# A change to a kernel

A Trainium2 kernel in raw Bass. Each change is traced through the code before it is run; then its result is given, and at the end why.

## The inputs

The reference program's inputs, by name, type and shape:

~~~text
L0_attn_a_x: float32 [2, 512, 256]
L0_attn_a_w_qkv: float32 [5120, 256]
L0_attn_a_w_o: float32 [256, 2048]
L0_attn_a_q_norm_w: float32 [128]
L0_attn_a_q_norm_b: float32 [128]
L0_attn_a_k_norm_w: float32 [128]
L0_attn_a_k_norm_b: float32 [128]
L0_attn_b_Wq: bfloat16 [256, 256]
L0_attn_b_bq: bfloat16 [256]
L0_attn_b_Wk: bfloat16 [256, 64]
L0_attn_b_bk: bfloat16 [64]
L0_attn_b_Wv: bfloat16 [256, 64]
L0_attn_b_bv: bfloat16 [64]
L0_attn_b_Wo: bfloat16 [256, 256]
L0_ffn_router_w: float32 [64, 256]
L0_ffn_router_bias: float32 [64]
L0_ffn_gate_w: float32 [64, 64, 256]
L0_ffn_up_w: float32 [64, 64, 256]
L0_ffn_down_w: float32 [64, 256, 64]
L0_ffn_sh_gate_w: float32 [2, 256, 256]
L0_ffn_sh_up_w: float32 [2, 256, 256]
L0_ffn_sh_down_w: float32 [2, 256, 256]
~~~

## The kernel

This version passes the check below. Parts that the changes do not touch are left out, as marked.

~~~python
from contextlib import ExitStack
import numpy as np
import concourse.bass as bass
from concourse import mybir
F32 = mybir.dt.float32
BF16 = mybir.dt.bfloat16
U32 = mybir.dt.uint32
ACT = mybir.ActivationFunctionType
ALU = mybir.AluOpType
AX = mybir.AxisListType.X
ds = bass.ds
P = 128
B, S, D = 2, 512, 256
N = B * S
NT = N // P
ST = S // P
KT = D // P
LN_EPS, HEAD_EPS = 1e-5, 1e-6
H, KV, HD = 16, 4, 128
REP = H // KV
QC, KC = REP * HD, HD
# ... lines 22 to 28 left out
PAD = 32
ROUNDS = B * BREP
JOBS = 6 * ROUNDS
BEHIND = 7
HALF_P = 5 * S
E, TOPK, F, CAP, SF = 64, 4, 64, 32, 512
SLOTS = E * CAP
EG = P // CAP
GROUPS = E // EG
LOW = 16896
# ... lines 39 to 46 stand in the diff
IN_BANK = [[3], [2, 0], [1]]
NB = len(IN_BANK)
IN_JOB = [[(3, 0)], [(2, 0), (0, 3 * P)], [(1, 0)]]
KEYS_IN_JOB = [[(0, 0)], [(1, 0), (3, 3 * P)], [(2, 0)]]
PART_AT = [0, 2 * S, 4 * S]
PART_OF = {0: (0, S, 0), 1: (1, S, 0), 3: (1, S, 3 * P), 2: (2, 2 * P, 0)}
TURNED_JOB = [(1, 1), (1, 2), (0, 0), (0, 1), (0, 2), (1, 0)]
STEPS = JOBS + 1
LAST_JOBS = [[(JOBS - 6, 6)], [(JOBS - 4, 0), (JOBS - 1, 2)], [(JOBS - 5, 6), (JOBS - 3, 4)], [(JOBS - 2, 0)]]
def program(nc, t, out):
    with ExitStack() as ctx:
        def sb(name, shape, dt=F32, stack=ctx):
            return stack.enter_context(nc.sbuf_tensor(name, shape, dt))
        def sem(name):
            return ctx.enter_context(nc.semaphore(name))
        ps = ctx.enter_context(nc.psum_tensor("ps", [P, 8, 512], F32))
        wide = ps[:, 4:7, :].rearrange("p a b -> p (a b)")
        x = sb("x_res", [P, NT, D])
        xn = sb("xn", [P, NT, D])
        xnT = sb("xnT", [P, KT, N])
# ... lines 67 to 103 left out
        wo = sb("w_o", [P, H, D], F32, in_a)
# ... lines 105 to 107 left out
        low = ExitStack()
# ... lines 109 to 111 left out
        hot0 = sb("hot0", [P, ST, TOPK, E], BF16, low)
# ... lines 113 to 133 left out
        front = (3 * ST * E + ST * TOPK * E // 2 + NT * E // 2 + PAIRS // 2 * E + PAIRS * E + PAIRS * GROUPS // 2 + 3 * PAIRS * GROUPS // 2
                 + NT * 16 + 9 * PAIRS + 4 * ST + 4 * GROUPS)
        sb("front_pad", [P, EARLY_SCRATCH - front], F32, low)
        hsh = sb("hsh", [P, FT, N], F32, low)
        xg = sb("xg", [P, GROUPS, D], F32, low)
        hot1 = sb("hot1", [P, ST, TOPK, E], BF16, low)
# ... lines 140 to 142 left out
        share = sb("share", [P, NT * TOPK], F32, low)
        xgT = sb("xgT", [P, 2, KT, P], F32, low)
        gact = sb("gact", [P, 2, F], F32, low)
        hg = sb("hg", [P, 2, 2, F], F32, low)
        hgT = sb("hgT", [P, 2, P], F32, low)
        low.close()
        ex, hot, in_group, id_rows = (ex0, ex1), (hot0, hot1), (in0, in1), (id0, id1)
        code = [codes[:, b] for b in range(B)]
# ... lines 151 to 161 stand in the diff
        bmT = sb("b_mT", [P, 2, S], F32, low)
        bv = sb("b_v", [P, B, ST, BKV, PAD], F32, low)
        boT = sb("b_oT", [P, S], F32, low)
        bqkv = sb("b_qkv", [P, 2, BCOLS], F32, low)
        bsn = sb("b_sn", [P, QK, BD], F32, low)
        brs = sb("b_rs", [P, ST, BKV], F32, low)
# ... lines 168 to 171 left out
        bo = xnT[:, 0].rearrange("p (n d) -> p n d", d=D)
        bwT = xnT[:, 1].rearrange("p (k s) -> p k s", s=S)
        sb("low_area", [P, LOW])
        wd = sb("w_down", [P, E // 2, D])
        wsg = sb("w_sgate", [P, KT, SF])
        wsu = sb("w_sup", [P, KT, SF])
        wsd = sb("w_sdown", [P, FT, D])
# ... lines 179 to 183 left out
        ids = sb("ids", [P, NT * TOPK, 3], BF16)
# ... lines 185 to 188 left out
        wob = sb("w_bo", [P, KT, D])
# ... lines 190 to 193 left out
        xn_dram = nc.dram_tensor("xn_rows", [N, D], F32).ap()
        z_dram = nc.dram_tensor("z_rows", [N * TOPK, D], F32).ap()
# ... lines 196 to 240 left out
        x_added = sem("x_added")
# ... lines 242 to 248 left out
        rows_ready = sem("rows_ready")
# ... lines 250 to 253 left out
        chosen_done = sem("chosen_done")
        pos_mm = sem("pos_mm")
        coded = sem("coded")
        id_mm = sem("id_mm")
        diag_made = sem("diag_made")
        sh_late = sem("sh_late")
# ... lines 260 to 266 stand in the diff
        xg_turned = sem("xg_turned")
        xgT_done = sem("xgT_done")
        gu_mm = sem("gu_mm")
        gact_done = sem("gact_done")
        hg_done = sem("hg_done")
        hg_turned = sem("hg_turned")
        hgT_done = sem("hgT_done")
# ... lines 274 to 280 stand in the diff
        b_pads = sem("b_pads")
        b_vpads = sem("b_vpads")
        b_mm = sem("b_mm")
        b_qkv = sem("b_qkv")
        b_cosp = sem("b_cosp")
        b_sinp = sem("b_sinp")
# ... lines 287 to 308 left out
        def steps(eng, body):
            first = LAG + 2
            for s in range(first):
                body(s, s)
            with eng.Fori(0, KV - 1) as i:
                for c in range(8):
                    body(i * 8 + (first + c), first + c, i)
            for s in range(first + 8 * (KV - 1), LAST):
# ... lines 317 to 323 stand in the diff
            return 4 if r < LAG and r % 2 == 1 else 0
        def first_of(v):
            return 4 * (v % 3 == 1)
        def group_of(r, i):
            return r // 8 if i is None else i + r // 8
        block = ctx.enter_context(nc.Block())
        @block.sync
        def _(sp):
            sp.dma_start(x[:, 0:ST, :], t["x"][0].rearrange("(n p) d -> p n d", p=P)).then_inc(ld_x[0], 16)
            sp.dma_start(ident[:], t["ident"]).then_inc(ld_id, 16)
            sp.dma_start(wq[:, 0], t["w_qkv"][0]).then_inc(ld_wq[0], 16)
            sp.dma_start(nvec[:], t["nvec"]).then_inc(ld_const, 16)
            sp.dma_start(cosf[:], t["cosf"]).then_inc(ld_const, 16)
            sp.dma_start(sinf[:], t["sinf"]).then_inc(ld_const, 16)
            sp.dma_start(x[:, ST:NT, :], t["x"][1].rearrange("(n p) d -> p n d", p=P)).then_inc(ld_x[1], 16)
            sp.dma_start(wg[:], t["w_gate"][0]).then_inc(ld_wg, 16)
            sp.dma_start(nbias[:], t["nbias"]).then_inc(ld_turn, 16)
            sp.dma_start(cosT[:], t["cosT"]).then_inc(ld_turn, 16)
            sp.dma_start(sinT[:], t["sinT"]).then_inc(ld_turn, 16)
            sp.dma_start(identb[:], t["identb"]).then_inc(ld_mask, 16)
            sp.dma_start(maskb[:], t["maskb"]).then_inc(ld_mask, 16)
            sp.dma_start(wq[:, 1], t["w_qkv"][1]).then_inc(ld_wq[1], 16)
            sp.dma_start(wo[:], t["w_o"]).then_inc(ld_wo, 16)
            for tile, name in ((wr, "w_router"), (rbias, "rbias"), (iota, "iota"), (iota_slot, "iota_slot"), (iota_group, "iota_group"),
                               (ids, "ids"), (unfilled, "unfilled"), (parity, "parity"), (tri, "tri"), (ones, "ones"),
                               (wsg, "w_sgate"), (wsu, "w_sup"), (wsd, "w_sdown")):
                sp.dma_start(tile[:], t[name]).then_inc(ld_sh, 16)
            sp.dma_start(z_dram.rearrange("(r p) d -> p r d", p=P),
                         t["nought"].unsqueeze(1).broadcast_to([P, NT * TOPK, D])).then_inc(cleared, 16)
            for g in range(2, KV):
                sp.wait_ge(gate_mm, 8 * (g - 1))
                sp.dma_start(wg[:], t["w_gate"][g - 1]).then_inc(ld_wg, 16)
                sp.wait_ge(kv_mm, 8 * (g - 1))
                sp.dma_start(wq[:, g % 2], t["w_qkv"][g]).then_inc(ld_wq[g % 2], 16)
            sp.wait_ge(gate_mm, 8 * (KV - 1))
            sp.dma_start(wg[:], t["w_gate"][KV - 1]).then_inc(ld_wg, 16)
            sp.wait_ge(oT_done, HEADS)
            sp.dma_start(wgu[:], t["w_gateup"]).then_inc(ld_gu, 16)
            sp.wait_ge(wo_mm, NT)
            sp.dma_start(wd[:], t["w_down"]).then_inc(ld_dn, 16)
            for tile, name in ((bb, "b_bias"), (bcos, "b_cos"), (bsin, "b_sin")):
                sp.dma_start(tile[:], t[name]).then_inc(ld_b, 16)
            def experts(l):
                if l > 0:
                    for g in range(GROUPS):
                        sp.wait_ge(xg_in[g], l * 16)
                for b in range(B):
                    sp.wait_ge(xn_ready, (2 * l + 1) * NT + (b + 1) * ST)
                    sp.dma_start(xn_dram[b * S:(b + 1) * S].rearrange("(n p) d -> p n d", p=P),
# ... lines 373 to 386 stand in the diff
            for n in range(0, NT, 2):
                sp.wait_ge(x_added, 3 * NT + n + 2)
                sp.dma_start(out.rearrange("b (n p) d -> p (b n) d", p=P)[:, n:n + 2], x[:, n:n + 2]).then_inc(stored, 16)
            sp.wait_ge(stored, NT // 2 * 16)
        @block.gpsimd
        def _(pool):
# ... lines 393 to 400 left out
            def step(s, r, i=None):
                if r == 1:
                    ln_power(0, 1)
                if 1 <= r <= TILES:
# ... lines 405 to 408 left out
                    pool.tensor_tensor(ma[:, 0:REP], nq[:, 0:REP], rotA[:, 0, n:n + 1].broadcast_to([P, REP, HD]),
                                       ALU.mult).then_inc(rotA_done, 1)
                    pool.tensor_tensor(ma[:, REP], nq[:, REP], rotA[:, 1, n], ALU.mult).then_inc(rotA_done, 1)
                if r < TILES:
# ... lines 413 to 415 left out
                    pool.tensor_tensor(hnm[:], hneg[:], hrs[:], ALU.mult).then_inc(head_rs, 1)
            steps(pool, step)
            def small_heads():
# ... lines 419 to 422 left out
                for m in range(NT):
                    pool.wait_ge(b_qkv, m + 1)
                    pool.tensor_tensor(bqk[:, m // ST, m % ST, :, 0:BD],
                                       bqkv[:, m % 2, 0:QW + KW].rearrange("p (h d) -> p h d", d=BD),
                                       bcos[:, m % ST:m % ST + 1].broadcast_to([P, QK, BD]), ALU.mult).then_inc(b_cosp, 1)
                    if m == 1:
                        pool.memset(bv[:, :, :, :, BD:PAD], 0.0).then_inc(b_vpads, 1)
                        pool.wait_ge(b_vpads, 1)
                        pool.memset(bv[:, :, :, :, BD], 1.0).then_inc(b_vpads, 1)
            def experts(l):
                for b in range(B):
                    ln_power(2 * l + 1, b)
                if l == 0:
# ... lines 436 to 448 stand in the diff
                        in_offset=bass.IndirectOffsetOnAxis(ap=token_of[:, g:g + 1], axis=0),
                        bounds_check=N - 1, oob_is_err=False).then_inc(xg_in[g], 16)
                pool.wait_ge(rows_ready, l + 1)
                pool.wait_ge(cleared, (l + 1) * 16)
                for g in range(GROUPS):
                    pool.wait_ge(yg_done, l * GROUPS + g + 1)
                    pool.indirect_dma_start(
                        out=z_dram, out_offset=bass.IndirectOffsetOnAxis(ap=row_of[:, g:g + 1], axis=0),
                        in_=xg[:, g], in_offset=None,
                        bounds_check=N * TOPK - 1, oob_is_err=False).then_inc(z_out, 16)
# ... lines 459 to 465 left out
        def _(act):
            def xnT_copies(r, banks=range(NT // 2)):
                for c in banks:
                    act.wait_ge(xn_turned, r * NT + 2 * c + 2)
                    nc.scalar.copy(xnT[:, :, c * 2 * P:(c + 1) * 2 * P].rearrange("p k (n q) -> p n k q", n=2),
# ... lines 471 to 479 left out
            def step(s, r, i=None):
                if r == 1:
                    xnT_copies(0, range(2, 4))
                if LAG < r < LAST:
                    act.wait_ge(p_turned, (s - LAG) * 3 - 2)
                    nc.scalar.copy(pT[:, 0:S], wide[:, 0:S]).then_inc(pT_done, 1)
                    act.wait_ge(p_turned, (s - LAG) * 3 - 1)
                    nc.scalar.copy(pT[:, S:2 * S], wide[:, S:2 * S]).then_inc(pT_done, 1)
                    act.wait_ge(p_turned, (s - LAG) * 3)
                    nc.scalar.copy(pT[:, 2 * S:WIDE], wide[:, 2 * S:WIDE]).then_inc(pT_done, 1)
                if 1 <= r <= TILES:
# ... lines 491 to 501 left out
                    nc.scalar.copy(vA[:, ((r - 1) // ST) % 2, (r - 1) % ST],
# ... lines 503 to 522 left out
            def small_heads():
                xnT_copies(2)
                def values(m):
                    act.wait_ge(b_qkv, m + 1)
                    nc.scalar.copy(bv[:, m // ST, m % ST, :, 0:BD],
                                   bqkv[:, m % 2, QW + KW:].rearrange("p (h d) -> p h d", d=BD)).then_inc(b_v, 1)
                def queries(r):
                    act.wait_ge(b_qturned, r + 1)
                    nc.scalar.copy(bqT[:, r % 2], ps[:, 4, :]).then_inc(b_qT, 1)
# ... lines 532 to 542 left out
                nc.scalar.copy(bkT[:, 0], ps[:, 5, :]).then_inc(b_kT, 1)
                queries(0)
                for v in range(STEPS):
# ... lines 546 to 548 left out
                    if c == 2:
# ... lines 550 to 552 left out
                        if r >= 2:
                            act.wait_ge(b_pv, r - 1)
                            nc.scalar.copy(boT[:], ps[:, 4, :]).then_inc(b_oT, 1)
                        if r == BREP + 2:
                            for k in range(KT):
                                act.wait_ge(b_wturned, k + 1)
                                nc.scalar.copy(bwT[:, k], ps[:, 6 + k, :]).then_inc(b_wT, 1)
                    if c == 5:
# ... lines 561 to 563 left out
                        nc.scalar.copy(bmT[:, r % 2], ps[:, 5, :]).then_inc(b_mT, 1)
                        if r == 2:
                            act.wait_ge(b_kturned, 2)
                            nc.scalar.copy(bkT[:, 1], ps[:, 7, :]).then_inc(b_kT, 1)
                done = JOBS - 6
                for k, jobs in enumerate(LAST_JOBS):
                    for u, bank in jobs:
                        done += 1
                        exponentials(u, done, bank)
                    if k == 0:
                        act.wait_ge(b_pv, ROUNDS - 1)
                        nc.scalar.copy(boT[:], ps[:, 4, :]).then_inc(b_oT, 1)
                act.wait_ge(b_pv, ROUNDS)
                nc.scalar.copy(boT[:], ps[:, 4, :]).then_inc(b_oT, 1)
                act.wait_ge(b_wturned, 3)
# ... lines 579 to 590 stand in the diff
                        nc.scalar.activation(ex[b][:, n], ps[:, ROUTE_BANK[b], n * E:(n + 1) * E], ACT.Exp,
# ... lines 592 to 606 stand in the diff
                        g, u = it, l * GROUPS + it
                        act.wait_ge(xg_turned, u + 1)
                        nc.scalar.copy(xgT[:, g % 2].rearrange("p k s -> p (k s)"),
                                       ps[:, g % 2, 0:KT * P]).then_inc(xgT_done, 1)
                    if 1 <= it <= GROUPS:
                        g, u = it - 1, l * GROUPS + it - 1
                        act.wait_ge(gu_mm, u + 1)
                        if g >= 2:
                            act.wait_ge(hg_done, 2 * u - 2)
                        nc.scalar.activation(gact[:, g % 2], ps[:, 2 + g % 2, 0:F], ACT.Silu).then_inc(gact_done, 1)
                    if it >= 2:
# ... lines 618 to 625 stand in the diff
        @block.vector
        def _(dve):
            def ln_tile(r, n):
                if r > 0:
                    dve.wait_ge(x_added, (r - 1) * NT + n + 1)
                dve.bn_stats(ln_st[:, n], x[:, n]).then_inc(ln_stats, 1)
            def ln_moments(r, b):
# ... lines 633 to 637 left out
                dve.tensor_scalar(ln_ve[:, at], ln_mv[:, at, 1], LN_EPS, None, ALU.add).then_inc(ln_var, 1)
            def ln_apply(r, b):
                dve.wait_ge(ln_rstd, 2 * r + b + 1)
                for n in range(b * ST, (b + 1) * ST):
                    dve.tensor_scalar(xn[:, n], x[:, n], ln_mv[:, n, 0:1], ln_rs[:, n:n + 1], ALU.subtract,
                                      ALU.mult).then_inc(xn_ready, 1)
# ... lines 644 to 651 left out
            for c, scale in enumerate((HD ** -0.5, 1.0)):
                for k, (table, into) in enumerate(((cosf, rotA), (sinf, rotB))):
                    dve.scalar_tensor_tensor(out=into[:, c], in0=table[:], scalar=scale,
                                             in1=nvec[:, 2 * c + k:2 * c + k + 1].broadcast_to([P, ST, HD]), op0=ALU.mult,
                                             op1=ALU.mult).then_inc(tab_made, 1)
            dve.wait_ge(ld_turn, 3 * 16)
            dve.tensor_scalar(nbias[:, 0:2], nbias[:, 0:2], HD ** -0.5, None, ALU.mult).then_inc(scaled, 1)
            def bias_tables():
                dve.wait_ge(swap_part, 2)
                dve.wait_ge(scaled, 1)
                for c in range(2):
                    dve.scalar_tensor_tensor(out=biasT[:, c], in0=cosT[:], scalar=nbias[:, 2 * c:2 * c + 1], in1=swapT[:, c],
                                             op0=ALU.mult, op1=ALU.add).then_inc(bias_made, 1)
            def add_output(n):
                dve.wait_ge(wo_mm, n + 1)
                dve.tensor_tensor(x[:, n], x[:, n], ps[:, OUT_BANK[n % len(OUT_BANK)], 0:D], ALU.add).then_inc(x_added, 1)
# ... lines 668 to 670 left out
            def step(s, r, i=None):
                J = REP + 1
                def rotated():
# ... lines 674 to 681 left out
                    dve.tensor_tensor(plain(mb[:, 0:REP]), swapped(nq[:, 0:REP]),
                                      plain(rotB[:, 0, n:n + 1]).broadcast_to([P, REP, 2, HD // 2]), ALU.mult).then_inc(rotB_done, 1)
                    dve.tensor_tensor(plain(mb[:, REP:J]), swapped(nq[:, REP:J]), plain(rotB[:, 1, n:n + 1]),
                                      ALU.mult).then_inc(rotB_done, 1)
                    dve.wait_ge(rotA_done, s * 2)
                    dve.wait_ge(rotB_done, s * 2)
                    dve.tensor_tensor(mb[:], ma[:], mb[:], ALU.add).then_inc(rope_done, 1)
# ... lines 689 to 694 left out
                def turned():
# ... lines 696 to 700 left out
                    dve.tensor_tensor(kT[:, st, n * P:(n + 1) * P], ps[:, 7, 0:P], biasT[:, 1, n * P:(n + 1) * P],
                                      ALU.add).then_inc(qkT_done, 1)
                    dve.tensor_tensor(qT[:, st, :, n * P:(n + 1) * P], ps[:, 3, :].rearrange("p (h q) -> p h q", h=REP),
                                      biasT[:, 0:1, n * P:(n + 1) * P].broadcast_to([P, REP, P]), ALU.add).then_inc(qkT_done, 1)
                def key_moments():
# ... lines 706 to 714 left out
                    dve.tensor_scalar(hve[:], hmv[:, :, 1], HEAD_EPS, None, ALU.add).then_inc(st_done, 1)
                    dve.tensor_scalar(hneg[:], hmv[:, :, 0], -1.0, None, ALU.mult).then_inc(st_done, 1)
# ... lines 717 to 738 left out
                if LAG <= r < LAST - 1:
# ... lines 740 to 744 left out
                    for i4 in range(ST):
                        at = SCORE_AT[i4]
                        dve.tensor_scalar(probs[:, at:at + (i4 + 1) * P], probs[:, at:at + (i4 + 1) * P],
                                          rinv[:, i4:i4 + 1], 0.5, ALU.mult, ALU.mult).then_inc(p_normed, 1)
                if r >= LAG + 1:
# ... lines 750 to 755 left out
                    dve.scalar_tensor_tensor(out=dst, in0=dst, scalar=1.0, in1=ps[:, 7, :], op0=ALU.add,
                                             op1=ALU.mult).then_inc(oT_done, 1)
# ... lines 758 to 766 left out
            def small_heads():
                dve.wait_ge(ld_b, 3 * 16)
                def biased(m, bank):
# ... lines 770 to 773 left out
                    dve.tensor_tensor(bqkv[:, m % 2], ps[:, bank, 0:BCOLS], bb[:], ALU.add).then_inc(b_qkv, 1)
# ... lines 775 to 777 left out
                    dve.tensor_tensor(bsn[:].rearrange("p h (u d) -> p h u d", u=2),
                                      bqkv[:, m % 2, 0:QW + KW].rearrange("p (h u d) -> p h u d", u=2, d=BD // 2)[:, :, ::-1],
                                      bsin[:, m % ST:m % ST + 1].rearrange("p o (u d) -> p o u d", u=2)
                                      .broadcast_to([P, QK, 2, BD // 2]), ALU.mult).then_inc(b_sinp, 1)
                def rotated(m):
# ... lines 783 to 785 left out
                    dve.tensor_tensor(at, at, bsn[:], ALU.add).then_inc(b_rot, 1)
# ... lines 787 to 795 left out
                def normalised(r, bank):
# ... lines 797 to 803 left out
                    dve.tensor_tensor(bo[:, :, j * BKV * BD:(j + 1) * BKV * BD].rearrange("p n (i d) -> p n i d", d=BD),
                                      heads[:, :, :, 0:BD], brs[:].unsqueeze(3).broadcast_to([P, ST, BKV, BD]),
                                      ALU.mult).then_inc(b_norm, 1)
# ... lines 807 to 809 left out
                for v in range(STEPS):
# ... lines 811 to 817 left out
                    if c == 2 and r == BREP + 3:
                        for k in range(2):
                            at = 2 * k
                            dve.wait_ge(b_wo, k + 1)
                            dve.tensor_tensor(x[:, at:at + 2], x[:, at:at + 2], ps[:, 6 + k, :].rearrange("p (n d) -> p n d", d=D),
                                              ALU.add).then_inc(x_added, 2)
# ... lines 824 to 833 left out
                for n in range(ST):
                    dve.wait_ge(b_wo, 2 + n + 1)
                    dve.tensor_tensor(x[:, ST + n], x[:, ST + n], ps[:, 2 + n, 0:D], ALU.add).then_inc(x_added, 1)
# ... lines 837 to 839 left out
            def link(op):
                nonlocal routed
                routed += 1
                op.then_inc(route, 1)
            def linked():
                dve.wait_ge(route, routed)
            def experts(l):
# ... lines 847 to 860 stand in the diff
                            ln_moments(2, n // ST)
                        if n == ST:
                            ln_apply(2, 0)
                        if n == NT - 1:
                            ln_apply(2, 1)
                def choose(b):
                    logits = ps[:, ROUTE_BANK[b], 0:ST * E].rearrange("p (n e) -> p n e", e=E)
                    dve.wait_ge(r_mm, 2 * l + b + 1)
                    dve.wait_ge(ex_done, (2 * l + b) * ST)
                    link(dve.tensor_tensor(lb[:], logits, rbias[:].unsqueeze(1).broadcast_to([P, ST, E]), ALU.add))
                    dve.tensor_reduce(negm[:], logits, AX, ALU.max, negate=True).then_inc(max_found, 1)
                    linked()
                    for n in range(ST):
                        link(dve.max(top[:, b * ST + n], lb[:, n]))
                    linked()
                    for n in range(ST):
                        link(dve.max_index(topi[:, b * ST + n], top[:, b * ST + n], lb[:, n]))
                    linked()
                    link(dve.tensor_copy(pairs(expert), topi[:, tiles(b), 0:TOPK]))
                    linked()
                    link(dve.tensor_tensor(hot[b][:], iota[:].unsqueeze(1).unsqueeze(1).broadcast_to([P, ST, TOPK, E]),
                                           pairs(expert).unsqueeze(3).broadcast_to([P, ST, TOPK, E]), ALU.is_equal))
                    linked()
                    link(dve.tensor_tensor(half_sum, hot[b][:, :, 0:2], hot[b][:, :, 2:4], ALU.add))
                    linked()
                    dve.tensor_tensor(chosen[:, tiles(b)], half_sum[:, :, 0], half_sum[:, :, 1], ALU.add).then_inc(chosen_done, 1)
                    link(dve.tensor_scalar(pairs(groupi), topi[:, tiles(b), 0:TOPK], 2, None, ALU.logical_shift_right))
                    link(dve.tensor_scalar(pairs(insidei), topi[:, tiles(b), 0:TOPK], 3, None, ALU.bitwise_and))
                    linked()
                    link(dve.tensor_copy(group[:], groupi[:]))
                    link(dve.tensor_scalar(code[b], insidei[:], float(CAP), None, ALU.mult))
                    linked()
                    link(dve.tensor_tensor(in_group[b][:], iota_group[:].unsqueeze(1).broadcast_to([P, PAIRS, GROUPS]),
                                           group[:].unsqueeze(2).broadcast_to([P, PAIRS, GROUPS]), ALU.is_equal))
                    linked()
                    link(dve.tensor_tensor(id_rows[b][:], in_group[b][:].unsqueeze(2).broadcast_to([P, PAIRS, 3, GROUPS]),
                                           ids[:, b * PAIRS:(b + 1) * PAIRS].unsqueeze(3).broadcast_to([P, PAIRS, 3, GROUPS]), ALU.mult))
                def find(b):
                    ahead = ps[:, ROUTE_BANK[b], ST * E:2 * ST * E].rearrange("p (n e) -> p n e", e=E)
                    dve.wait_ge(pos_mm, 2 * l + b + 1)
                    linked()
                    link(dve.tensor_tensor(prod[b].rearrange("p (n j) e -> p n j e", j=TOPK), hot[b][:],
                                           ahead.unsqueeze(2).broadcast_to([P, ST, TOPK, E]), ALU.mult))
                    linked()
                    link(dve.tensor_reduce(place[:], prod[b], AX, ALU.add))
                    linked()
                    link(dve.tensor_scalar(dropped[:], place[:], float(CAP), 1024.0, ALU.is_ge, ALU.mult))
                    link(dve.tensor_tensor(code[b], code[b], place[:], ALU.add))
                    linked()
                    link(dve.tensor_tensor(code[b], code[b], dropped[:], ALU.add))
                    linked()
                    for n in range(ST):
                        at = slice(n * TOPK, (n + 1) * TOPK)
                        dve.tensor_tensor(found[b][:, at], iota_slot[:].unsqueeze(1).broadcast_to([P, TOPK, P]),
                                          code[b][:, at].unsqueeze(2).broadcast_to([P, TOPK, P]), ALU.is_equal).then_inc(coded, 1)
                def shares_part(b, n):
                    linked()
                    link(dve.tensor_tensor(scratch[:].rearrange("p (n j) e -> p n j e", j=TOPK), hot[b][:, n:n + 2],
                                           ex[b][:, n:n + 2].unsqueeze(2).broadcast_to([P, 2, TOPK, E]), ALU.mult))
                    linked()
                    link(dve.tensor_reduce(score[:, n * TOPK:(n + 2) * TOPK], scratch[:], AX, ALU.add))
                def shares_end(b):
                    linked()
                    link(dve.tensor_reduce(total[:, 0], pairs(score), AX, ALU.add))
                    linked()
                    link(dve.reciprocal(total[:, 1], total[:, 0]))
                    linked()
                    link(dve.tensor_tensor(pairs(share[:, b * PAIRS:(b + 1) * PAIRS]), pairs(score),
                                           total[:, 1].unsqueeze(2).broadcast_to([P, ST, TOPK]), ALU.mult))
                def share_diagonals(n):
                    linked()
                    dve.tensor_tensor(share_diag[:, n], ident[:].unsqueeze(1).broadcast_to([P, ON_PE, P]),
                                      share[:, n * TOPK:n * TOPK + ON_PE].unsqueeze(2).broadcast_to([P, ON_PE, P]),
                                      ALU.mult).then_inc(diag_made, 1)
                def shares(b):
                    dve.wait_ge(ex_done, (2 * l + b + 1) * ST)
                    for n in range(0, ST, 2):
                        shares_part(b, n)
# ... lines 939 to 947 stand in the diff
                    add_output(4)
                    choose(0)
                    add_output(5)
                    find(0)
                    add_output(6)
                    shares(0)
# ... lines 954 to 964 left out
                table = ps[:, ID_BANK, 0:3 * GROUPS].rearrange("p (v g) -> p v g", g=GROUPS)
                dve.wait_ge(id_mm, l + 1)
                link(dve.tensor_copy(row_b[:], table[:, 2]))
                linked()
                link(dve.scalar_tensor_tensor(out=pair_row[:], in0=table[:, 1], scalar=float(P), in1=row_b[:],
                                              op0=ALU.mult, op1=ALU.add))
                linked()
# ... lines 972 to 979 stand in the diff
                        dve.wait_ge(gact_done, u + 1)
                        if g >= 2:
                            dve.wait_ge(hg_turned, u - 1)
                        for c in range(2):
                            dve.scalar_tensor_tensor(out=hg[:, g % 2, c], in0=gact[:, g % 2], scalar=parity[:, c:c + 1],
                                                     in1=ps[:, 2 + g % 2, F:2 * F], op0=ALU.mult, op1=ALU.mult).then_inc(hg_done, 1)
                    if it >= 3:
                        g, u = it - 3, l * GROUPS + it - 3
                        dve.wait_ge(dn_mm, u + 1)
                        dve.tensor_copy(xg[:, g], ps[:, 6 + g % 2, 0:D]).then_inc(yg_done, 1)
                    if it in (1, 2) and l > 0:
                        shares_part(0, 2 * it - 2)
                    if it == 3 and l > 0:
                        shares_end(0)
                    if it in (4, 5):
                        shares_part(1, 2 * it - 8)
                    if it == 6:
# ... lines 997 to 1007 stand in the diff
        @block.tensor
        def _(pe):
            def turn_xn(r, b):
                for n in range(b * ST, (b + 1) * ST):
                    pe.wait_ge(xn_ready, r * NT + n + 1)
                    for k in range(KT):
# ... lines 1014 to 1029 left out
            def project_out(n):
# ... lines 1031 to 1035 left out
                if n >= len(OUT_BANK):
                    pe.wait_ge(x_added, n - len(OUT_BANK) + 1)
                for h in range(H):
                    mm = pe.matmul(ps[:, OUT_BANK[n % len(OUT_BANK)], 0:D], oT[:, h, n // ST, (n % ST) * P:(n % ST + 1) * P],
# ... lines 1040 to 1049 left out
            def step(s, r, i=None):
# ... lines 1051 to 1096 left out
                def project_queries(s, r):
# ... lines 1098 to 1106 left out
                    elif r >= 2:
                        pe.wait_ge(norm_done, (s - 1) * J)
                    project(ps[:, first_bank(r), :], s, r, i, 0, QC).then_inc(q_mm, 1)
                def project_keys(s, r):
                    if r >= LAG:
                        pe.wait_ge(v_done, s)
                    elif r >= 2:
# ... lines 1114 to 1154 left out
            def small_heads():
# ... lines 1156 to 1170 left out
                def scores_of(v, n, at):
                    r, half, bank = v // 6, v % 6 // 3, first_of(v)
                    for u in range(2):
                        rows = slice((2 * half + u) * PAD, (2 * half + u + 1) * PAD)
                        pe.matmul(ps[:, bank + u, at:at + (n + 1) * P], bqT[rows, r % 2, n * P:(n + 1) * P],
                                  bkT[rows, r // BREP, 0:(n + 1) * P], start=True, stop=False)
# ... lines 1177 to 1180 left out
                def turned_of(w, bank, m, at):
                    r, half = w // 6, TURNED_JOB[w % 6][0]
                    for u in range(2):
                        rows = slice((2 * half + u) * PAD, (2 * half + u + 1) * PAD)
                        mm = pe.matmul(ps[:, bank + u, at:at + S - m * P], bkT[rows, r // BREP, m * P:(m + 1) * P],
                                       bmT[rows, r % 2, m * P:S], start=True, stop=False)
# ... lines 1187 to 1191 left out
                def banks_free(v):
# ... lines 1193 to 1200 left out
                    elif c == 4:
# ... lines 1202 to 1207 left out
                        if r == BREP + 3:
                            pe.wait_ge(x_added, 2 * NT + ST)
                    elif v > 0:
# ... lines 1211 to 1245 left out
                def out_small(n, bank, at):
                    for k in range(KT):
                        mm = pe.matmul(ps[:, bank, at:at + D], bwT[:, k, n * P:(n + 1) * P], wob[:, k],
# ... lines 1249 to 1274 left out
                for v in range(STEPS):
# ... lines 1276 to 1283 left out
                    if c == 2:
# ... lines 1285 to 1296 left out
                        if r == BREP + 3:
                            pe.wait_ge(b_wT, 2)
                            for k in range(2):
                                out_small(2 * k, 6 + k, 0)
                                out_small(2 * k + 1, 6 + k, D).then_inc(b_wo, 1)
# ... lines 1302 to 1338 left out
            def experts(l):
                def router(b):
                    pe.wait_ge(xnT_ready, (2 * l + 1) * NT // 2 + (b + 1) * ST // 2)
                    for n in range(ST):
                        for k in range(KT):
                            mm = pe.matmul(ps[:, ROUTE_BANK[b], n * E:(n + 1) * E],
# ... lines 1345 to 1347 left out
                def positions(b):
                    pe.wait_ge(chosen_done, 2 * l + b + 1)
                    pe.wait_ge(ex_done, (2 * l + b + 1) * ST)
                    at, mine = ps[:, ROUTE_BANK[b], ST * E:2 * ST * E], chosen[:, b * ST:(b + 1) * ST]
# ... lines 1352 to 1360 left out
                def slot_ids(b):
                    at = ps[:, ID_BANK, 0:3 * GROUPS]
                    if b == 0:
                        pe.matmul(at, identb[:], unfilled[:], start=True, stop=False)
                    for n in range(ST):
                        pe.wait_ge(coded, (2 * l + b) * ST + n + 1)
                        for q in range(n * TOPK, (n + 1) * TOPK):
                            mm = pe.matmul(at, found[b][:, q], id_rows[b][:, q].rearrange("p v g -> p (v g)"),
# ... lines 1369 to 1392 stand in the diff
                    turn_xn(1, 0)
                    project_out(5)
                    router(0)
                    project_out(6)
                    positions(0)
# ... lines 1398 to 1434 stand in the diff
                        pe.wait_ge(xg_in[g], (l + 1) * 16)
                        for k in range(KT):
                            mm = pe.transpose(ps[:, g % 2, k * P:(k + 1) * P], xg[:, g, k * P:(k + 1) * P], ident[:])
                        mm.then_inc(xg_turned, 1)
                    if 1 <= it <= GROUPS:
                        g, u = it - 1, l * GROUPS + it - 1
# ... lines 1441 to 1454 left out
                    if it >= 3:
                        g, u = it - 3, l * GROUPS + it - 3
                        pe.wait_ge(hgT_done, u + 1)
                        if g >= 2:
                            pe.wait_ge(yg_done, u - 1)
                        for e in range(EG):
# ... lines 1461 to 1490 stand in the diff
            experts(1)
def constants():
    f = np.float32
    inv = f(1) / (f(1e6) ** (np.arange(0, HD, 2, dtype=f) / f(HD)))
    ang = np.outer(np.arange(S, dtype=f), inv).astype(f)
    c, s = np.cos(ang).astype(f), np.sin(ang).astype(f)
# ... lines 1497 to 1504 left out
    return {
# ... lines 1506 to 1510 left out
        "ids": np.stack(np.broadcast_arrays(np.arange(NT * TOPK)[None] % TOPK, np.arange(NT * TOPK)[None] // TOPK - NT, row[:, None]),
                        2).astype(f).astype(bf),
        "unfilled": np.tile(np.repeat(np.array([0, NT, 0], dtype=f), GROUPS), (P, 1)).astype(bf),
        "nought": np.zeros((P, D), f),
# ... lines 1515 to 1525 left out
def laid_out(i):
    apart = np.concatenate([np.arange(0, HD, 2), np.arange(1, HD, 2)])
    w = np.asarray(i["L0_attn_a_w_qkv"])
    q = w[:H * HD].reshape(KV, REP, HD, D)[:, :, apart].reshape(KV, QC, D)
    gate = w[H * HD:2 * H * HD].reshape(KV, QC, D)
    k = w[2 * H * HD:2 * H * HD + KV * HD].reshape(KV, HD, D)[:, apart]
    v = w[2 * H * HD + KV * HD:].reshape(KV, HD, D)
    w = np.concatenate([q, k, v], 1)
    rows = lambda a: np.broadcast_to(np.asarray(a)[None], (P,) + np.asarray(a).shape)
# ... lines 1535 to 1541 left out
    wo_b = by_round(bw[6].T).T.reshape(KT, P, D)
    return {
        "w_bqkv": np.concatenate(bw[0:3], 1).reshape(KT, P, BCOLS).transpose(1, 0, 2),
        "b_bias": rows(np.concatenate(bw[3:6])),
# ... lines 1546 to 1548 left out
        "w_sdown": g("sh_down_w").transpose(0, 2, 1).reshape(FT, P, D).transpose(1, 0, 2),
        "w_router": g("router_w").reshape(E, KT, P).transpose(2, 1, 0),
        "rbias": rows(g("router_bias")),
        "w_gateup": np.concatenate([g("gate_w"), g("up_w")], 1).reshape(E, 2 * F, KT, P).transpose(3, 2, 0, 1),
        "w_down": g("down_w").transpose(0, 2, 1).reshape(E // 2, P, D).transpose(1, 0, 2),
        "x": np.asarray(i["L0_attn_a_x"]),
        "w_qkv": w.reshape(KV, COLS, KT, P).transpose(0, 3, 2, 1),
        "w_gate": gate.reshape(KV, QC, KT, P).transpose(0, 3, 2, 1),
        "w_o": np.asarray(i["L0_attn_a_w_o"]).T.reshape(H, P, D).transpose(1, 0, 2),
        "nvec": rows(np.stack([vec[0], vec[0][swap], vec[2], vec[2][swap]])),
        "nbias": np.stack([vec[1], vec[1][swap], vec[3], vec[3][swap]], 1),
    }
def kernel(**inputs):
# ... lines 1562 to 1566 left out
    out = nc.dram_tensor("out_x", (B, S, D), F32, kind="ExternalOutput").ap()
# ... lines 1568 to 1570 left out
~~~

## The check

Each version is built for the chip and then run in the instruction-level simulator with its race detector on. The run must end, and the outputs must be finite and agree with the reference within bounds. A version can fail by a data race, a semaphore race, a deadlock, NaN or inf, wrong values, a read of memory that it has not written, or a refusal by the build. The simulator fills memory that was never written with NaN and refuses most reads of bytes that still belong to an earlier tile.

## Change 1, to the kernel above

~~~diff
--- before.py
+++ after.py
@@ -39,8 +39,9 @@
 FT = SF // P
 PAIRS = ST * TOPK
 EARLY_SCRATCH = 4608
-ON_PE = 2
-SUM_BANK = (4, 5, 7, 2, 0, 3, 1, 6)
+ON_PE = 3
+SUM_AT = ((5, 0), (5, D), (0, 0), (1, 0), (2, 0), (3, 0), (4, 0), (6, 0))
+UP_BANK = (3, 6, 7, 0, 1, 3, 6, 7)
 SCORE_AT = [2 * S - P, 2 * S, S, 0]
 TURNED_AT = [0, S, 2 * S, 2 * S - P]
 WIDE = 2 * S + 2 * P
@@ -151,11 +152,15 @@
         prod = [a[:].rearrange("p (q e) -> p q e", e=E) for a in (area0, area1)]
         found = [a[:].bitcast(BF16).rearrange("p (q c) -> p q c", c=P) for a in (area0, area1)]
         half_sum = scratch[:, 0:ST].rearrange("p a e -> p (a e)").bitcast(BF16).rearrange("p (n a e) -> p n a e", a=2, e=E)
-        hup = xg[:, 0:2 * FT].rearrange("p g d -> p (g d)").rearrange("p (c s) -> p c s", s=S)
         low = ExitStack()
         share_diag = sb("share_diag", [P, NT, ON_PE, P], F32, low)
+        rows_4 = sb("rows_4", [P, TOPK, D], F32, low)
+        sb("past_front", [P, EARLY_SCRATCH - NT * ON_PE * P - TOPK * D + FT * N + GROUPS * D], F32, low)
+        rows_56 = sb("rows_56", [P, 2, TOPK, D], F32, low)
+        sb("past_share", [P, NT * TOPK], F32, low)
+        rows_7 = sb("rows_7", [P, TOPK, D], F32, low)
         low.close()
-        rows = xg[:].rearrange("p (n j) d -> p n j d", j=TOPK)
+        rows = [xg[:, n * TOPK:(n + 1) * TOPK] for n in range(ST)] + [rows_4[:], rows_56[:, 0], rows_56[:, 1], rows_7[:]]
         low = ExitStack()
         bqk = sb("b_qk", [P, B, ST, QK, PAD], F32, low)
         bPT = sb("b_PT", [P, 3, HALF_P], F32, low)
@@ -260,7 +265,6 @@
         sh_mm = sem("sh_mm")
         sh_act = sem("sh_act")
         sh_up = sem("sh_up")
-        sh_h = sem("sh_h")
         sd_mm = sem("sd_mm")
         sd_add = sem("sd_add")
         xg_in = [sem(f"xg_in{g}") for g in range(GROUPS)]
@@ -274,7 +278,7 @@
         dn_mm = sem("dn_mm")
         yg_done = sem("yg_done")
         z_out = sem("z_out")
-        rows_in = [sem(f"rows_in{i}") for i in range(ST)]
+        rows_in = [sem(f"rows_in{i}") for i in range(NT)]
         mixed = sem("mixed")
         ld_b = sem("ld_b")
         ld_bw = sem("ld_bw")
@@ -317,7 +321,7 @@
                 body(s, s)
         XN_BANKS = ((0, 1, 6, 7), (4, 5, 6, 7), (4, 5, 0, 3), (4, 5, 6, 7))
         PROJECT_BANK = (7, 2, 4, 5)
-        UP_BANK, ROUTE_BANK, ID_BANK = (3, 6), (2, 4), 5
+        ROUTE_BANK, ID_BANK = (2, 4), 5
         OUT_BANK = (0, 1, 3)
         GATES_IN = {0: ((0, 2), (1, 3)), 1: ((2, 2), (3, 6)), 2: ((4, 2),), 3: ((5, 6),)}
         def first_bank(r):
@@ -373,14 +377,12 @@
                                  xn[:, b * ST:(b + 1) * ST]).then_inc(xn_out, 16)
                 sp.wait_ge(z_out, (l + 1) * GROUPS * 16)
                 for n in range(NT):
-                    if n >= ST:
-                        sp.wait_ge(x_added, (2 * l + 1) * NT + n - ST + 1)
-                    sp.dma_start(rows[:, n % ST].rearrange("p j d -> p (j d)"),
+                    sp.dma_start(rows[n].rearrange("p j d -> p (j d)"),
                                  z_dram[n * TOPK * P:(n + 1) * TOPK * P].rearrange("(p j) d -> p (j d)", j=TOPK)) \
-                        .then_inc(rows_in[n % ST], 16)
+                        .then_inc(rows_in[n], 16)
             experts(0)
-            for n in range(ST):
-                sp.wait_ge(rows_in[n], 2 * 16)
+            for n in range(NT):
+                sp.wait_ge(rows_in[n], 16)
             sp.dma_start(z_dram.rearrange("(r p) d -> p r d", p=P),
                          t["nought"].unsqueeze(1).broadcast_to([P, NT * TOPK, D])).then_inc(cleared, 16)
             experts(1)
@@ -436,13 +438,8 @@
                     pool.wait_ge(wo_mm, NT)
                     pool.dma_start(wb[:], t["w_bqkv"]).then_inc(ld_bw, 16)
                     pool.dma_start(wob[:], t["w_bo"]).then_inc(ld_bw, 16)
-                for c in range(FT):
-                    pool.wait_ge(sh_act, l * 2 * FT + c + 1)
-                    pool.wait_ge(sh_up, l * FT + c + 1)
-                    pool.tensor_tensor(hsh[:, c, 0:S], hsh[:, c, 0:S], hup[:, c], ALU.mult).then_inc(sh_h, 1)
                 pool.wait_ge(tokens_ready, l + 1)
                 pool.wait_ge(xn_out, (l + 1) * B * 16)
-                pool.wait_ge(sh_h, (l + 1) * FT)
                 for g in range(GROUPS):
                     pool.indirect_dma_start(
                         out=xg[:, g], out_offset=None, in_=xn_dram,
@@ -579,12 +576,9 @@
                 nc.scalar.copy(bwT[:, 0], ps[:, 0, :]).then_inc(b_wT, 1)
             def experts(l):
                 def gates(c):
-                    act.wait_ge(sh_mm, (l * 2 * FT + c + 1) * 2 - 1)
+                    act.wait_ge(sh_mm, l * 2 * FT + c + 1)
                     nc.scalar.activation(hsh[:, c % FT, c // FT * S:(c // FT + 1) * S], ps[:, c % 2, :],
                                          ACT.Silu).then_inc(sh_act, 1)
-                    if c < FT:
-                        act.wait_ge(sh_mm, (l * 2 * FT + c + 1) * 2)
-                        nc.scalar.copy(hup[:, c], ps[:, UP_BANK[c % 2], :]).then_inc(sh_up, 1)
                 def weights(b):
                     act.wait_ge(max_found, 2 * l + b + 1)
                     for n in range(ST):
@@ -592,15 +586,9 @@
                                              bias=negm[:, n:n + 1]).then_inc(ex_done, 1)
                 xnT_copies(2 * l + 1, range(2))
                 weights(0)
-                if l == 0:
-                    gates(0)
                 xnT_copies(2 * l + 1, range(2, 4))
-                if l > 0:
-                    weights(1)
-                    gates(0)
-                if l == 0:
-                    weights(1)
-                for c in range(1, 2 * FT - 2):
+                weights(1)
+                for c in range(2 * FT):
                     gates(c)
                 for it in range(GROUPS + 2):
                     if it < GROUPS:
@@ -618,8 +606,6 @@
                         g, u = it - 2, l * GROUPS + it - 2
                         act.wait_ge(hg_turned, u + 1)
                         nc.scalar.copy(hgT[:, g % 2], ps[:, 4, 0:P]).then_inc(hgT_done, 1)
-                for c in range(2 * FT - 2, 2 * FT):
-                    gates(c)
             experts(0)
             small_heads()
             experts(1)
@@ -847,14 +833,15 @@
                 tiles = lambda b: slice(b * ST, (b + 1) * ST)
                 pairs = lambda a: a[:, 0:PAIRS].rearrange("p (n j) -> p n j", j=TOPK)
                 def add_rows(n):
-                    dve.wait_ge(rows_in[n % ST], (l * NT // ST + n // ST + 1) * 16)
+                    dve.wait_ge(rows_in[n], (l + 1) * 16)
                     for j in range(ON_PE, TOPK):
                         linked()
-                        link(dve.scalar_tensor_tensor(out=x[:, n], in0=rows[:, n % ST, j], scalar=share[:, n * TOPK + j:n * TOPK + j + 1],
+                        link(dve.scalar_tensor_tensor(out=x[:, n], in0=rows[n][:, j], scalar=share[:, n * TOPK + j:n * TOPK + j + 1],
                                                       in1=x[:, n], op0=ALU.mult, op1=ALU.add))
                     linked()
-                    dve.wait_ge(sd_mm, l * NT + n + 1)
-                    dve.tensor_tensor(x[:, n], x[:, n], ps[:, SUM_BANK[n], 0:D], ALU.add).then_inc(x_added, 1)
+                    bank, at = SUM_AT[n]
+                    dve.wait_ge(sd_mm, l * NT + max(n + 1, 2))
+                    dve.tensor_tensor(x[:, n], x[:, n], ps[:, bank, at:at + D], ALU.add).then_inc(x_added, 1)
                     if l == 0:
                         ln_tile(2, n)
                         if n % ST == ST - 1:
@@ -939,9 +926,9 @@
                     shares_end(b)
                 def late(c):
                     dve.wait_ge(sh_act, l * 2 * FT + c + 1)
-                    dve.wait_ge(sh_mm, (l * 2 * FT + c + 1) * 2)
-                    at = hsh[:, c % FT, S:2 * S]
-                    dve.tensor_tensor(at, at, ps[:, UP_BANK[c % 2], :], ALU.mult).then_inc(sh_late, 1)
+                    dve.wait_ge(sh_up, l * 2 * FT + c + 1)
+                    at = hsh[:, c % FT, c // FT * S:(c // FT + 1) * S]
+                    dve.tensor_tensor(at, at, ps[:, UP_BANK[c], :], ALU.mult).then_inc(sh_late, 1)
                 if l == 0:
                     dve.wait_ge(ld_sh, 13 * 16)
                     ln_apply(1, 0)
@@ -972,8 +959,8 @@
                 dve.tensor_scalar(token_of[:], pair_row[:], float(N - 1), None, ALU.min).then_inc(tokens_ready, 1)
                 dve.scalar_tensor_tensor(out=row_of[:], in0=pair_row[:], scalar=float(TOPK), in1=table[:, 0],
                                          op0=ALU.mult, op1=ALU.add).then_inc(rows_ready, 1)
-                late(4)
-                late(5)
+                for c in range(2 * FT):
+                    late(c)
                 for it in range(1, GROUPS + 3):
                     if it <= GROUPS:
                         g, u = it - 1, l * GROUPS + it - 1
@@ -997,11 +984,8 @@
                         shares_end(1)
                     if 7 <= it < 7 + NT:
                         share_diagonals(it - 7)
-                late(6)
                 for n in range(NT):
                     add_rows(n)
-                    if n == 1:
-                        late(7)
             experts(0)
             small_heads()
             experts(1)
@@ -1369,24 +1353,25 @@
                                            start=False, stop=(b == B - 1 and q == PAIRS - 1))
                     if b == B - 1:
                         mm.then_inc(id_mm, 1)
-                def hidden_half(c, bank, w):
+                def hidden(c, bank, w):
                     for k in range(KT):
                         mm = pe.matmul(ps[:, bank, :], w[:, k, (c % FT) * P:(c % FT + 1) * P],
                                        xnT[:, k, (c // FT) * S:(c // FT + 1) * S], start=(k == 0), stop=(k == KT - 1))
-                    mm.then_inc(sh_mm, 1)
-                def hidden_gate(c):
+                    return mm
+                def gate(c):
                     if c >= 2:
                         pe.wait_ge(sh_act, l * 2 * FT + c - 1)
-                    hidden_half(c, c % 2, wsg)
-                def hidden_up(c):
-                    if 2 <= c < 2 + FT:
-                        pe.wait_ge(sh_up, l * FT + c - 1)
-                    elif c >= 2 + FT:
-                        pe.wait_ge(sh_late, l * FT + c - 1 - FT)
-                    hidden_half(c, UP_BANK[c % 2], wsu)
-                def hidden(c):
-                    hidden_gate(c)
-                    hidden_up(c)
+                    hidden(c, c % 2, wsg).then_inc(sh_mm, 1)
+                def up(c):
+                    if UP_BANK[c] < 2:
+                        pe.wait_ge(sh_act, l * 2 * FT + 2 * FT - 1 + UP_BANK[c])
+                    if UP_BANK[c] in UP_BANK[:c]:
+                        pe.wait_ge(sh_late, l * 2 * FT + UP_BANK.index(UP_BANK[c]) + 1)
+                    hidden(c, UP_BANK[c], wsu).then_inc(sh_up, 1)
+                def shared_out(n):
+                    bank, at = SUM_AT[n]
+                    for f in range(FT):
+                        pe.matmul(ps[:, bank, at:at + D], hsh[:, f, n * P:(n + 1) * P], wsd[:, f], start=(f == 0 and at == 0), stop=False)
                 if l == 0:
                     pe.wait_ge(ld_sh, 13 * 16)
                     project_out(4)
@@ -1398,37 +1383,47 @@
                     project_out(7)
                     slot_ids(0)
                     pe.wait_ge(x_added, NT - 1)
-                    hidden(0)
+                    gate(0)
                     turn_xn(1, 1)
                     pe.wait_ge(x_added, NT)
-                    hidden_gate(1)
+                    gate(1)
                     router(1)
-                    hidden_up(1)
-                    hidden(2)
+                    for c in range(2, 5):
+                        gate(c)
                     positions(1)
-                    hidden(3)
-                    hidden_gate(4)
+                    for c in range(5, 2 * FT):
+                        gate(c)
+                    up(0)
                     slot_ids(1)
-                    hidden_up(4)
+                    early = 1
                 else:
                     turn_xn(3, 0)
                     router(0)
                     turn_xn(3, 1)
                     router(1)
-                    hidden(0)
+                    gate(0)
+                    gate(1)
                     positions(0)
-                    hidden(1)
+                    for c in range(2, 5):
+                        gate(c)
                     positions(1)
-                    hidden(2)
+                    for c in range(5, 2 * FT):
+                        gate(c)
                     slot_ids(0)
-                    hidden(3)
+                    up(0)
+                    up(1)
                     slot_ids(1)
-                    hidden(4)
-                hidden(5)
+                    early = 2
+                for c in range(early, 2 * FT):
+                    up(c)
+                pe.wait_ge(rows_ready, l + 1)
+                pe.wait_ge(sh_late, l * 2 * FT + FT)
+                shared_out(0)
+                shared_out(1)
                 if l == 0:
                     pe.wait_ge(ld_gu, 16)
                     pe.wait_ge(ld_dn, 16)
-                pe.wait_ge(sh_late, l * FT + 2)
+                pe.wait_ge(sh_late, (l + 1) * 2 * FT)
                 for it in range(GROUPS + 3):
                     if it < GROUPS:
                         g = it
@@ -1461,30 +1456,18 @@
                             mm = pe.matmul(ps[e * CAP:(e + 1) * CAP, 6 + g % 2, 0:D], hgT[:, g % 2, e * CAP:(e + 1) * CAP],
                                            wd[:, (g * EG + e) // 2], start=True, stop=True)
                         mm.then_inc(dn_mm, 1)
-                def shared_out(n):
-                    for f in range(FT):
-                        pe.matmul(ps[:, SUM_BANK[n], 0:D], hsh[:, f, n * P:(n + 1) * P], wsd[:, f], start=(f == 0), stop=False)
                 def weighted_rows(n):
-                    pe.wait_ge(rows_in[n % ST], (l * NT // ST + n // ST + 1) * 16)
+                    bank, at = SUM_AT[n]
+                    pe.wait_ge(rows_in[n], (l + 1) * 16)
                     pe.wait_ge(diag_made, l * NT + n + 1)
                     for j in range(ON_PE):
-                        mm = pe.matmul(ps[:, SUM_BANK[n], 0:D], share_diag[:, n, j], rows[:, n % ST, j], start=False, stop=(j == ON_PE - 1))
+                        mm = pe.matmul(ps[:, bank, at:at + D], share_diag[:, n, j], rows[n][:, j], start=False, stop=(j == ON_PE - 1 and n > 0))
                     mm.then_inc(sd_mm, 1)
-                pe.wait_ge(sh_h, (l + 1) * FT)
-                shared_out(0)
-                shared_out(1)
+                for n in range(2, NT - 1):
+                    shared_out(n)
                 pe.wait_ge(yg_done, (l + 1) * GROUPS)
-                shared_out(2)
-                shared_out(3)
-                hidden(6)
-                weighted_rows(0)
-                weighted_rows(1)
-                hidden(7)
-                weighted_rows(2)
-                weighted_rows(3)
-                pe.wait_ge(sh_late, (l + 1) * FT)
-                for n in range(ST, NT):
-                    shared_out(n)
+                shared_out(NT - 1)
+                for n in range(NT):
                     weighted_rows(n)
             experts(0)
             small_heads()
~~~

### Trace

1. The diff, in order.
 - Constants: `ON_PE` 2 to 3. `SUM_BANK` becomes `SUM_AT` (bank, column). `UP_BANK` gets eight entries.
 - SBUF: `hup` goes. `share_diag` grows, and `rows_4`, `rows_56`, `rows_7` overlay the low area. `rows` is a list of eight.
 - Semaphores: `sh_h` goes, and `rows_in` has NT entries.
 - sync: eight row loads without `x_added` waits.
 - gpsimd: the `hsh` multiply and the `sh_h` wait go.
 - scalar: the up copies go, and all eight gates precede the expert loop.
 - vector: `late(c)` for eight c before the loop, and `add_rows` reads `SUM_AT`.
 - tensor: `gate`/`up` are split, and `shared_out(0)`, `shared_out(1)` move before the loop, the others after it.

2. Sizes: ST=4, NT=8, FT=4, GROUPS=16, PAIRS=16. `share_diag` takes 8·3·128=3072 words, 0..3072. `rows_4` takes 3072..4096. `past_front` takes 4608−3072−1024+4096+4096=8704, ending at 12800. `rows_56` takes 12800..14848, then 32 words, then `rows_7` 14880..15904. The old layout has `hsh` at 4608..8704, `xg` at 8704..12800, and `hot1` (512 words) at 12800. Two of the left-out second-batch tiles have sizes by the front formula of 128 and 384, and an area of 1024 makes 2048, so `share` would start at 14848. `rows_7` then lies over `xgT`, `gact`, `hg` and part of `hgT`. The end is below LOW=16896.

3. Does the larger `share_diag` strike a live tile? The front formula's large terms are 768+512+256+512+1024=3072, and its small terms sum to 864. If the declarations follow that order (they are left out), index tiles such as `row_of` lie above 3072. `share_diagonals` starts at it=7, after `shares_end(1)` at it=6, so the scores are finished. This closes on the formula, with the order unseen.

4. Are the row loads ordered against old readers? `sp.wait_ge(z_out, (l + 1) * GROUPS * 16)` needs every scatter, hence every `yg_done`, hence every `dn_mm`. Readers of `xgT`, `hgT`, `xg`, `row_of` and the second-batch tiles are behind that. Each `rows_in[n]` gets 16 per layer, and readers wait for (l+1)·16. The second clear waits for 16 on all eight. No fault here.

5. Gates. Gate c uses bank c%2. For c=2 the PE waits `sh_act` ≥ 8l+1, and for c=7 it waits 8l+6, each the copy of gate c−2. `sh_mm` counts one per gate and ACT waits 8l+c+1. The counts agree.

6. Ups. c=0,1,2 use banks 3, 6, 7. c=3 uses bank 0 after `sh_act` 8l+7 (gate 6), and c=4 uses bank 1 after 8l+8 (gate 7). c=5,6,7 return to 3, 6, 7 after `sh_late` 8l+1, +2, +3. `router(1)` has waited for all `xnT_ready`, so the turned data in 6 and 7 is copied. `project_out(5)` left bank 3 before `x_added` NT. These reuses close.

7. Is there a cycle? `up(5)` needs `late(0)`, which the DVE runs after `id_mm`. `slot_ids(1)` is issued before `up(5)`. `gate(2)` needs ACT past `weights(1)`, which needs `max_found` from `choose(1)`, and `router(1)` is already issued. In layer 1 `positions(0)` precedes `gate(2)`, so `find(0)` can pass in either order. No cycle shows.

8. Bank 5, two sums. `shared_out(0)` starts with start=True. `shared_out(1)` never does, so its columns find clear bits and overwrite, as the Trainium skill's PSUM page states for later groups in a bank. `rows_ready` covers the table reads. The DVE waits for `max(n + 1, 2)`, so it does not read tile 0 while tile 1 is being written. The expert loop uses 0/1, 2/3, 4, 6/7, so bank 5 stays untouched.

9. The other sums: n=2..6 in banks 0, 1, 2, 3, 4, and n=7 in bank 6. After the loop the PE has passed the `hgT_done` waits, which cover bank 4 and, through `hg_done`, banks 2 and 3. Bank 6 follows the full `yg_done` wait. Their writes are safe at the start.

10. Who takes these banks after the sums? `XN_BANKS[2] = (4, 5, 0, 3)` is unchanged. `xnT_copies` treats index c as tiles 2c and 2c+1, so in `small_heads` the turned tiles 0, 1 go to bank 4, tiles 2, 3 to 5, tiles 4, 5 to 0 and tiles 6, 7 to 3. `turn_xn` waits `xn_ready` ≥ 2·8+1 for its first tile.

11. When does that count arrive? In `add_rows`, `if n == ST: ln_apply(2, 0)` runs after the add for n=4. The DVE then still has tiles 5, 6, 7 to add, and tile 6 sits in bank 4. The PE, after `weighted_rows(7)`, enters `small_heads`. Nothing now ties `weighted_rows(7)` to the DVE's adds: all rows load together and the sums after tile 1 use separate banks. The first round-2 transpose can thus write bank 4, columns 0..256, once `xn_ready` is 17, while `add_rows(6)` has yet to read `ps[:, 4, 0:D]`.

12. Does anything close this? `add_rows(6)` waits on `sd_mm` ≥ 7 and `rows_in[6]`, and does not hold the PE. Formerly `SUM_BANK` gave banks 4, 5, 7, 2 to n=0..3, all read before `ln_apply(2, 0)`, and banks 0, 3 to n=4, 5, read before `ln_apply(2, 1)`. `PROJECT_BANK = (7, 2, 4, 5)` fits the same halves. The old order thus came from `xn_ready` alone, and the new placement of n=6 loses it. Lines 1014–1029 and 1156–1170 are left out. An `x_added` wait there could close it, but no printed line does.

13. One secondary place: the pool's pad memset in `small_heads` covers the low area start, now also `rows_4`, which DVE reads for j=3. Its waits (419–422) are left out, so it stays undecided.

14. Forecast: the layer-0 expert sums should compute correctly until the hand-over. There the PE transpose into bank 4 and the DVE read of tile 6's sum are unordered. The skill's PSUM page calls a TensorE write beside a VectorE read in one bank and quadrant a collision. A race report is expected before any comparison of values.

Verdict before the run: it fails with a data race (chance of passing: 17 in 100).

### Result

The version failed with a data race.

~~~text
PsumBankConflict: PSUM bank conflict (core 0): DVE READ(ps) and the earlier PE WRITE(ps) both use PSUM bank 4, partitions 0-31, and nothing orders them: the earlier instruction is PE instruction #1619 and engine DVE is only synchronized with PE instructions through #1602.
Prior Instruction I-5528 :  PE Matmult out=[dt.float32@ps_set+2048:[[4096, 128], [1, 384]]] in=[dt.float32@w_bqkv_set+384:[[768, 128], [1, 384]], dt.float32@xnT_set+1280:[[2048, 128], [1, 128]]] start_tensor_calc=False stop_tensor_calc=True tile_size=(128, 128) tile_position=(0, 0)  update:S[b_mm]++1
Current Instruction I-3163 : DVE TensorTensor wait:S[sd_mm]>=7 out=[dt.float32@x_res_set+1536:[[2048, 128], [1, 256]]] in=[dt.float32@x_res_set+1536:[[2048, 128], [1, 256]], dt.float32@ps_set+2048:[[4096, 128], [1, 256]]] op=AluOpType.add  update:S[x_added]++1
~~~

## Trying a fix

Steps 11 and 12 found this fault. The DVE read with `sd_mm` >= 7 is `add_rows(6)`; the PE write in bank 4, incrementing `b_mm`, is tile 2's projection through `PROJECT_BANK`, not the transpose. Tiles 5 to 7 need the banks they had before; tile 4 may use bank 4.

~~~diff
--- before.py
+++ after.py
@@ -41,5 +41,5 @@
 EARLY_SCRATCH = 4608
 ON_PE = 3
-SUM_AT = ((5, 0), (5, D), (0, 0), (1, 0), (2, 0), (3, 0), (4, 0), (6, 0))
+SUM_AT = ((5, 0), (5, D), (0, 0), (2, 0), (4, 0), (3, 0), (1, 0), (6, 0))
 UP_BANK = (3, 6, 7, 0, 1, 3, 6, 7)
 SCORE_AT = [2 * S - P, 2 * S, S, 0]
~~~

Banks 5, 0, 2 and 4 are now read by tiles 0 to 4, whose adds precede `ln_apply(2, 0)`. Tiles 5, 6 and 7 return to banks 3, 1 and 6, as in the passing kernel. All banks used before the last `yg_done` wait are already free after the expert loop, and no count changes. The remaining risk is the left-out pool wait before the pad memset over `rows_4`, and wrong values not yet compared. Chance of passing: 82 in 100.

The patched version passed the check.

The run confirms the new order of `SUM_AT`; the patched version was not run on a chip. It cures the fault without a wait and gives up no part of the change. "Tiles 5 to 7 need the banks they had before" is too strong: by the printed lines any bank outside 7, 2, 4, 5 that is free will do. That the left-out lines of `small_heads` do not write banks 1, 3 and 6 too early rests on the pass alone. Nor do all three "return": the change had left tiles 5 and 7 in banks 3 and 6.

## Why change 1 failed

By the Trainium skill's PSUM page, a TensorE write and a VectorE read of one bank and quadrant must be ordered. Before the change the load of rows 7 waited on `x_added` of tile 3, so `weighted_rows(7)` came after the reads of tiles 0 to 3. Later tiles sat in banks outside `PROJECT_BANK`. The change puts tile 6's sum in bank 4, while `ln_apply(2, 0)` raises `xn_ready` and so admits the PE's round-2 work right after the add of tile 4. The chip does not arbitrate, so it could collide or add overwritten data (not run).

The trace in hindsight. One sentence of step 12 is false: the old order did not come from `xn_ready` alone. The old load of rows 7 waited for `x_added` of tile 3, and `weighted_rows(7)` waited for that load, so the reads of banks 4, 5, 7 and 2 were also ordered before `small_heads` that way. The slip does not change the verdict: that wait covered only the reads of tiles 0 to 3, not that of tile 6, and the change removes it. Step 11 and the rest of step 12 decided it. Step 14 named the transpose into bank 4. The reported pair is a later projection into the same bank, whose table step 12 quoted; the transposes into it are likely also unordered. Step 3 rested on an unseen declaration order, and step 13 on left-out pool waits. The patched version keeps both placements and passes, so the checker finds no fault there.

To carry over. When PSUM sums are moved to other banks, check each bank's next user in the following phase: some chain of waits or queue order must put that user after the read of that particular sum, not merely after the read of an earlier tile.
